# A change to a kernel

A Trainium2 kernel in Tile for eight cores. Each change is traced through the code before it is run; then its result is given, and at the end why.

## The reference

~~~python
import numpy as np
import jax
import jax.numpy as jnp
def _softmax(x, axis=-1):
    return jax.nn.softmax(x, axis=axis)
def _gelu(x):
    return jax.nn.gelu(x, approximate=True)
def _silu(x):
    return jax.nn.silu(x)
def _sigmoid(x):
    return jax.nn.sigmoid(x)
def _layernorm(x, axis=-1, eps=1e-05):
    m = jnp.mean(x, axis=axis, keepdims=True)
    v = jnp.var(x, axis=axis, keepdims=True)
    return (x - m) / jnp.sqrt(v + eps)
def _scatter_add(tgt, idx, src, axis=0):
    return tgt.at[idx].add(src)
def _segment_sum(src, seg, n):
    return jax.ops.segment_sum(src, seg, n)
kernel_name = 'mk_adaln_d1_jaxref_r8_f7d8bc'
def setup_float32(seed: int=0):
    np.random.seed(seed)
    _w = jnp.asarray
    def _L0_attn_setup():
        import jax, jax.numpy as jnp
        import numpy as np
        DECAY = 0.9
        key = jax.random.key(0)
        ks = jax.random.split(key, 8)
        B, L, d_model = (4, 256, 128)
        d_state = 16
        d_inner = 2 * d_model
        x = jax.random.normal(ks[0], (B, L, d_model), dtype=jnp.float32)
        Win = jax.random.normal(ks[1], (d_model, d_inner), dtype=jnp.float32) / np.sqrt(d_model)
        bin_ = jnp.zeros((d_inner,), dtype=jnp.float32)
        Bp = jax.random.normal(ks[2], (d_inner, d_state), dtype=jnp.float32) * 0.01
        Cp = jax.random.normal(ks[3], (d_state, d_inner), dtype=jnp.float32) * 0.01
        Dp = jnp.ones((d_inner,), dtype=jnp.float32)
        Wout = jax.random.normal(ks[4], (d_inner, d_model), dtype=jnp.float32) / np.sqrt(d_inner)
        bout = jnp.zeros((d_model,), dtype=jnp.float32)
        return {'x': x, 'Win': Win, 'bin_': bin_, 'Bp': Bp, 'Cp': Cp, 'Dp': Dp, 'Wout': Wout, 'bout': bout}
    _L0_attn_in = _L0_attn_setup()
    def _L0_ffn_setup():
        import jax, jax.numpy as jnp
        import numpy as np
        E = 8
        K = 2
        D = 128
        F = 512
        EPS = 1e-05
        def _layernorm(h, g, b):
            mu = h.mean(axis=-1, keepdims=True)
            var = ((h - mu) ** 2).mean(axis=-1, keepdims=True)
            return (h - mu) * jax.lax.rsqrt(var + EPS) * g[:, None, :] + b[:, None, :]
        key = jax.random.key(0)
        ks = jax.random.split(key, 8)
        B, S = (2, 256)
        x = jax.random.normal(ks[0], (B, S, D), dtype=jnp.float32)
        Wr = jax.random.normal(ks[1], (D, E), dtype=jnp.float32) / np.sqrt(D)
        br = jnp.zeros((E,), dtype=jnp.float32)
        W1 = jax.random.normal(ks[2], (E, D, F), dtype=jnp.float32) / np.sqrt(D)
        b1 = jnp.zeros((E, F), dtype=jnp.float32)
        g1 = jnp.ones((E, F), dtype=jnp.float32)
        be1 = jnp.zeros((E, F), dtype=jnp.float32)
        W2 = jax.random.normal(ks[3], (E, F, D), dtype=jnp.float32) / np.sqrt(F)
        b2 = jnp.zeros((E, D), dtype=jnp.float32)
        g2 = jnp.ones((E, D), dtype=jnp.float32)
        be2 = jnp.zeros((E, D), dtype=jnp.float32)
        return {'x': x, 'Wr': Wr, 'br': br, 'W1': W1, 'b1': b1, 'g1': g1, 'be1': be1, 'W2': W2, 'b2': b2, 'g2': g2, 'be2': be2}
    _L0_ffn_in = _L0_ffn_setup()
    _L0_c = _w((lambda *s: np.random.randn(*s).astype(np.float32) * 0.05)(16, 128))
    _L0_wmod = _w((lambda *s: np.random.randn(*s).astype(np.float32) * 0.05)(128, 6 * 128) * 128 ** (-0.5))
    _d = {'L0_attn_x': _L0_attn_in['x'], 'L0_attn_Win': _L0_attn_in['Win'], 'L0_attn_bin_': _L0_attn_in['bin_'], 'L0_attn_Bp': _L0_attn_in['Bp'], 'L0_attn_Cp': _L0_attn_in['Cp'], 'L0_attn_Dp': _L0_attn_in['Dp'], 'L0_attn_Wout': _L0_attn_in['Wout'], 'L0_attn_bout': _L0_attn_in['bout'], 'L0_ffn_Wr': _L0_ffn_in['Wr'], 'L0_ffn_br': _L0_ffn_in['br'], 'L0_ffn_W1': _L0_ffn_in['W1'], 'L0_ffn_b1': _L0_ffn_in['b1'], 'L0_ffn_g1': _L0_ffn_in['g1'], 'L0_ffn_be1': _L0_ffn_in['be1'], 'L0_ffn_W2': _L0_ffn_in['W2'], 'L0_ffn_b2': _L0_ffn_in['b2'], 'L0_ffn_g2': _L0_ffn_in['g2'], 'L0_ffn_be2': _L0_ffn_in['be2'], 'L0_c': _L0_c, 'L0_wmod': _L0_wmod}
    _x0 = _d['L0_attn_x']
    _d['L0_attn_x'] = jax.random.normal(jax.random.fold_in(jax.random.key(0), 1), (16, 512, 128), dtype=_x0.dtype)
    del _x0
    return _d
def reference_float32(L0_attn_x, L0_attn_Win, L0_attn_bin_, L0_attn_Bp, L0_attn_Cp, L0_attn_Dp, L0_attn_Wout, L0_attn_bout, L0_ffn_Wr, L0_ffn_br, L0_ffn_W1, L0_ffn_b1, L0_ffn_g1, L0_ffn_be1, L0_ffn_W2, L0_ffn_b2, L0_ffn_g2, L0_ffn_be2, L0_c, L0_wmod):
    def _L0_attn_ref(x, Win, bin_, Bp, Cp, Dp, Wout, bout):
        import jax, jax.numpy as jnp
        import numpy as np
        DECAY = 0.9
        B, L, _ = x.shape
        d_inner, d_state = Bp.shape
        xi = jax.nn.silu(x @ Win + bin_)
        xt_seq = jnp.swapaxes(xi, 0, 1)
        def step(h, xt):
            h = h * DECAY + xt[:, :, None] * Bp[None, :, :]
            y = jnp.einsum('bij,ji->bi', h, Cp) + Dp * xt
            return (h, y)
        h0 = jnp.zeros((B, d_inner, d_state), dtype=x.dtype)
        _, ys = jax.lax.scan(step, h0, xt_seq)
        y = jnp.swapaxes(ys, 0, 1)
        return y @ Wout + bout
    def _L0_ffn_ref(x, Wr, br, W1, b1, g1, be1, W2, b2, g2, be2):
        import jax, jax.numpy as jnp
        import numpy as np
        E = 8
        K = 2
        D = 128
        F = 512
        EPS = 1e-05
        def _layernorm(h, g, b):
            mu = h.mean(axis=-1, keepdims=True)
            var = ((h - mu) ** 2).mean(axis=-1, keepdims=True)
            return (h - mu) * jax.lax.rsqrt(var + EPS) * g[:, None, :] + b[:, None, :]
        B, S, _ = x.shape
        xt = x.reshape(-1, D)
        logits = xt @ Wr + br
        p = jax.nn.softmax(logits, axis=-1)
        probs, idx = jax.lax.top_k(p, K)
        probs = probs / probs.sum(axis=-1, keepdims=True)
        h = jnp.einsum('td,edf->etf', xt, W1) + b1[:, None, :]
        h = _layernorm(jax.nn.relu(h), g1, be1)
        y = jnp.einsum('etf,efd->etd', h, W2) + b2[:, None, :]
        y = _layernorm(jax.nn.relu(y), g2, be2)
        gate = (jax.nn.one_hot(idx, E, dtype=x.dtype) * probs[..., None]).sum(axis=1)
        out = jnp.einsum('te,etd->td', gate, y)
        return out.reshape(B, S, D)
    x = L0_attn_x
    mod = (_silu(L0_c) @ L0_wmod).reshape(L0_c.shape[0], 6, 1, -1)
    sa, ca, ga, sb, cb, gb = (mod[:, 0], mod[:, 1], mod[:, 2], mod[:, 3], mod[:, 4], mod[:, 5])
    ga = (2 * (ga >= 0) - 1) * jnp.maximum(jnp.abs(ga), 0.25)
    gb = (2 * (gb >= 0) - 1) * jnp.maximum(jnp.abs(gb), 0.25)
    h = _layernorm(x, axis=-1) * (1 + ca) + sa
    x = x + ga * _L0_attn_ref(h, L0_attn_Win, L0_attn_bin_, L0_attn_Bp, L0_attn_Cp, L0_attn_Dp, L0_attn_Wout, L0_attn_bout)
    h = _layernorm(x, axis=-1) * (1 + cb) + sb
    x = x + gb * _L0_ffn_ref(h, L0_ffn_Wr, L0_ffn_br, L0_ffn_W1, L0_ffn_b1, L0_ffn_g1, L0_ffn_be1, L0_ffn_W2, L0_ffn_b2, L0_ffn_g2, L0_ffn_be2)
    return x
_drawn_inputs = setup_float32
def setup_float32(seed=0):
    import zlib
    import numpy as np
    out = dict(_drawn_inputs(seed))
    spreads = {'L0_attn_bin_': (0.0, 0.301),
     'L0_attn_Dp': (1.0, 0.2),
     'L0_attn_bout': (0.0, 0.1),
     'L0_ffn_br': (0.0, 0.1),
     'L0_ffn_b1': (0.0, 0.3),
     'L0_ffn_g1': (1.0, 0.2),
     'L0_ffn_be1': (0.0, 0.363),
     'L0_ffn_b2': (0.0, 0.376),
     'L0_ffn_g2': (1.0, 0.2),
     'L0_ffn_be2': (0.0, 0.451)}
    factors = {'L0_attn_Bp': 8.0, 'L0_attn_Cp': 8.0}
    for name, (base, spread) in spreads.items():
        noise = np.random.default_rng([zlib.crc32(name.encode()), seed]).standard_normal(out[name].shape)
        drawn = base * np.exp(spread * noise) if base else spread * noise
        out[name] = jnp.asarray(drawn.astype(out[name].dtype))
    for name, factor in factors.items():
        out[name] = (out[name] * factor).astype(out[name].dtype)
    return out
def setup_inputs():
    return {k: jnp.asarray(v).astype(jnp.bfloat16) for k, v in setup_float32(0).items()}
def reference(**inputs):
    out = reference_float32(**{k: v.astype(jnp.float32) for k, v in inputs.items()})
    return jax.tree.map(lambda v: v.astype(jnp.bfloat16), out)
~~~

## The kernel

This version passes the check below. Parts that the changes do not touch are left out, as marked.

~~~python
from concourse import mybir
import concourse.bass as bass
from concourse.libnrt import PhysicalAddress, get_dma_mask_from_physical
ACT = mybir.ActivationFunctionType
ALU = mybir.AluOpType
AX = mybir.AxisListType
ET = mybir.EngineType
BF = mybir.dt.bfloat16
F32 = mybir.dt.float32
U32 = mybir.dt.uint32
EPS = 1e-5
def input_shard_spec():
    cores = ("core_a", "core_b", "hbm")
    return {"L0_attn_x": (cores, None, None), "L0_c": (cores, None)}
def wait(n):
    for _ in range(n):
        yield
def pump(g, n=1):
    for _ in range(n):
        next(g, None)
def kernel(tc, ins, outs):
    nc = tc.nc
    out = outs[0]
    x = ins["L0_attn_x"]
    with (
        nc.allow_non_contiguous_dma(reason="small parameter vectors"),
# ... lines 27 to 39 stand in the diff
        rows1 = cp.tile([4, 128], BF, name="rows1")
# ... lines 41 to 44 left out
        bp = cp.tile([128, 2, 16], BF, name="bp")
# ... lines 46 to 63 stand in the diff
            nc.sync.dma_start(
                out=w2[:, e0 : e0 + n], in_=ins["L0_ffn_W2"][e0 : e0 + n].rearrange("e (c p) d -> p e c d", c=4)
            )
        nc.gpsimd.memset(ident[:], 1.0)
        nc.gpsimd.affine_select(out=ident[:], in_=ident[:], pattern=[[-1, 128]], compare_op=ALU.is_equal, fill=0.0, base=0, channel_multiplier=1)
        nc.sync.dma_start(out=x_sb[:, 0], in_=xv[:, 0])
        nc.scalar.dma_start(out=rows0[:], in_=ins["L0_c"][:, :])
        nc.sync.dma_start(out=x_sb[:, 1], in_=xv[:, 1])
        nc.scalar.dma_start(out=wmod[:], in_=ins["L0_wmod"][:, :])
        nc.gpsimd.dma_start(out=cpt[:], in_=ins["L0_attn_Cp"][:, :])
        nc.gpsimd.dma_start(out=bp[:], in_=ins["L0_attn_Bp"].rearrange("(j p) s -> p j s", p=128))
        nc.gpsimd.dma_start(out=rows1[0:2], in_=ins["L0_attn_bin_"].rearrange("(j p) -> j p", p=128))
        nc.sync.dma_start(out=win[:], in_=ins["L0_attn_Win"][:, :])
        nc.sync.dma_start(out=rows1[2:4], in_=ins["L0_attn_Dp"].rearrange("(j p) -> j p", p=128))
        nc.sync.dma_start(out=wout[:], in_=ins["L0_attn_Wout"].rearrange("(j p) d -> p j d", p=128))
# ... lines 79 to 91 stand in the diff
        ldw1(2, 2)
        ldw2(4, 2)
# ... lines 94 to 102 stand in the diff
        gab = cp.tile([128, 2, 2, 128], F32, name="gab")
        gat = cp.tile([128, 2, 2, 128], BF, name="gat")
        wws = cp.tile([128, 2, 2, 128], BF, name="wws")
        pvf = cp.tile([128, 2, 2], F32, name="pvf")
# ... lines 107 to 116 stand in the diff
            g = gsrc[i][:, b * 128 : b * 128 + 128]
            nc.vector.tensor_scalar(sgn[:, i, b], g, 0.0, 0.5, ALU.is_ge, ALU.subtract)
            nc.vector.scalar_tensor_tensor(gab[:, i, b], sgn[:, i, b], 4.0, g, ALU.mult, ALU.mult)
            nc.vector.scalar_tensor_tensor(gat[:, i, b], gab[:, i, b], 0.5, sgn[:, i, b], ALU.max, ALU.mult)
# ... lines 121 to 127 stand in the diff
            yield
            nc.vector.tensor_tensor(rem[:], sil[:], sp[:, 0], ALU.subtract)
            nc.vector.tensor_copy(sp[:, 1], rem[:])
            nc.vector.tensor_tensor(sp[:, 2], rem[:], sp[:, 1], ALU.subtract)
# ... lines 132 to 138 stand in the diff
            gmm(0)
            nc.vector.tensor_tensor(bc[:], bp[:], ct2[:, 0:32].rearrange("p (j s) -> p j s", j=2), ALU.mult)
            nc.vector.tensor_reduce(wsc[:], bc[:], AX.X, ALU.add)
            nc.scalar.copy(pvf[:].rearrange("p a j -> p (a j)"), ct2[:, 32:36])
            for i in range(2):
                sc = wsc[:] if i == 0 else pvf[:, 1]
                nc.gpsimd.tensor_tensor(wws[:, i], wout[:], sc.unsqueeze(2).broadcast_to([128, 2, 128]), ALU.mult)
            yield
            m_v = mg[:, 0, 0:8].rearrange("p (i b) -> p i b", b=2)
            nc.vector.tensor_copy(mod[:, 0::2], m_v[:, 0::2])
            nc.vector.tensor_scalar(mod[:, 1::2], m_v[:, 1::2], 1.0, None, ALU.add)
# ... lines 150 to 161 stand in the diff
                    nc.tensor.matmul(
# ... lines 163 to 165 left out
                        start=k == 0,
# ... lines 167 to 178 stand in the diff
                    nc.scalar.activation(w2g[:, e, c, 0:128], w2[:, e, c], ACT.Copy, scale=vecf[:, 1, e, c : c + 1])
# ... lines 180 to 197 stand in the diff
            ve = wp.tile([128, 8], F32, name="ve")
            nc.vector.tensor_scalar(ve[:, :n], var_ap, EPS, None, ALU.add)
            nc.gpsimd.tensor_tensor(out_ap, ve[:, :n], nhalf[:, :n], ALU.pow)
        def ln_gen(src, xsrc, dst, b, name, i, gaps, cpy=None):
            mv = wp.tile([128, 4, 2], F32, name=name + "mv")
            st = wp.tile([128, 4, 6], F32, name=name + "st")
            for t in range(4):
                nc.vector.bn_stats(st[:, t], src[:, t])
            for t in range(4):
                nc.vector.bn_aggr(mv[:, t], st[:, t])
            rs = wp.tile([128, 4], F32, name=name + "rs")
            rsqrt(rs[:], mv[:, :, 1], 4)
            if cpy is not None:
                nc.scalar.copy(cpy[:], src)
            yield from wait(gaps[0])
            xn = wp.tile([128, 4, 128], BF, name=name + "xn")
            on_act = b == 1 and i == 0
            if on_act:
                nmr = wp.tile([128, 4], F32, name=name + "nmr")
                nc.vector.scalar_tensor_tensor(nmr[:], mv[:, :, 0], -1.0, rs[:], ALU.mult, ALU.mult)
            for t in range(4):
                if on_act:
                    nc.scalar.activation(xn[:, t], xsrc[:, t], ACT.Identity, bias=nmr[:, t : t + 1], scale=rs[:, t : t + 1])
# ... lines 221 to 227 stand in the diff
            if b == 0:
                nc.vector.tensor_scalar(dst[:], tp[:], mod[:, 2 * i + 1, b : b + 1], mod[:, 2 * i, b : b + 1], ALU.mult, ALU.add)
            else:
                nc.scalar.activation(dst[:], tp[:], ACT.Identity, bias=mod[:, 2 * i, b : b + 1], scale=mod[:, 2 * i + 1, b : b + 1])
        def phase1(b, R):
            hT = wp.tile([128, 512], BF, name="hT")
            yield from ln_gen(x_sb[:, b], x_sb[:, b], hT, b, "l1", 0, (1, 1, 1))
            yield
            xi = wp.tile([128, 2, 512], BF, name="xi")
            for j in range(2):
                u = zt(name="u")
# ... lines 239 to 252 stand in the diff
            yield
            z1 = wp.tile([128, 512], BF, name="z1")
            nc.vector.tensor_tensor_scan(z1[:], dec[:], si[:], 0.0, ALU.mult, ALU.add)
            yield
            z1v = z1[:].rearrange("d (p t) -> d t p", t=4)
# ... lines 258 to 274 stand in the diff
            mx = wp.tile([128, 4, 8], F32, name="mx")
            mi = wp.tile([128, 4, 8], U32, name="mi")
            for t in range(4):
# ... lines 278 to 283 stand in the diff
            nc.vector.tensor_tensor(df[:], mx[:, :, 0], mx[:, :, 1], ALU.subtract)
            ab = wp.tile([128, 2, 4], F32, name="ab")
            nc.vector.tensor_tensor(ab[:, 0], ix[:, :, 0], ix[:, :, 1], ALU.min)
            nc.vector.tensor_tensor(ab[:, 1], ix[:, :, 0], ix[:, :, 1], ALU.max)
            sw = wp.tile([128, 4], F32, name="sw")
            nc.vector.tensor_tensor(sw[:], ix[:, :, 0], ix[:, :, 1], ALU.is_lt)
            oh = wp.tile([128, 2, 4, 8], F32, name="oh")
            nc.vector.tensor_tensor(
                oh[:].rearrange("p k t e -> p (k t) e"),
                ab[:].rearrange("p k t -> p (k t)").unsqueeze(2).broadcast_to([128, 8, 8]),
                iota8[:].unsqueeze(1).broadcast_to([128, 8, 8]),
                ALU.is_equal,
            )
            nc.vector.scalar_tensor_tensor(df[:], sw[:], 0.5, df[:], ALU.subtract, ALU.mult)
# ... lines 298 to 327 stand in the diff
                H["h"] = hp.tile([128, 4, 512], BF, name="h")
                H["hs"] = hp.tile([128, 4, 512], BF, name="hs")
            h, hs = H["h"], H["hs"]
            z = zt(name="zf")
            nc.tensor.matmul(z[:], w1[:, e, c * 128 : c * 128 + 128], R["x2T"][:], start=True, stop=True)
            nc.scalar.activation(h[:, c], z[:], ACT.Relu, bias=vecf[:, 0, e, c : c + 1])
            n = hs_split[b]
            if c < n:
                nc.gpsimd.tensor_tensor(hs[:, c], h[:, c], h[:, c], ALU.mult)
            if c == 3:
                nc.vector.tensor_tensor(hs[:, n:4], h[:, n:4], h[:, n:4], ALU.mult)
# ... lines 339 to 345 left out
        def mm2s(H, t):
            o = (t % 2) * 130
            for c in range(4):
                nc.tensor.matmul(H["Q"][:, t // 2, o + 129 : o + 130], H["hs"][:, c, t * 128 : t * 128 + 128], ones[:, 0:1], start=c == 0, stop=c == 3)
        def select(e, H, R, k):
            if e == 0 and k == 0:
                R["S"] = wp.tile([128, 2, 4, 130], F32, name="S")
            S = R["S"]
            Qv = H["Q"][:, :, 0:260].rearrange("p a (b f) -> p a b f", b=2)
            Sv = S[:, k].rearrange("p (a b) f -> p a b f", a=2)
            if e == k:
                nc.vector.tensor_copy(Sv, Qv)
            elif e - k in range(1, 7):
# ... lines 359 to 427 stand in the diff
        pump(A)
        pump(A)
# ... lines 430 to 435 stand in the diff
        nc.gpsimd.memset(w2g[:, :, :, 128:130], 1.0)
        scale_w2(0, nc.gpsimd)
        pump(A)
        pump(B)
        pump(A)
        pump(A)
        pump(B)
        pump(A)
        scale_w2(1, nc.gpsimd)
        pump(B)
        pump(B)
        pump(M)
        pump(A)
        pump(A)
        scale_w2(2, nc.gpsimd)
        pump(A)
        pump(B)
# ... lines 453 to 482 stand in the diff
                    select(steps[s - 1][1], Hs[s - 1], Rs[steps[s - 1][0]], k)
            if b == 1 and e == 0:
# ... lines 485 to 491 stand in the diff
                mm2(e, Hs[s], t)
                if t >= 2:
                    mm2s(Hs[s], 2 * t - 4)
                    mm2s(Hs[s], 2 * t - 3)
                pump(bg[b], 1)
                if L1 is not None:
# ... lines 498 to 506 stand in the diff
            for arm in tc.SwitchCoreId([ET.Pool, ET.SP, ET.Activation], n=128):
# ... lines 508 to 511 left out
                dst = peers[0]
                dpa = PhysicalAddress.from_phys(dst, node_id=arm.node_id_4)
# ... lines 514 to 519 left out
                else:
                    mask = get_dma_mask_from_physical(pa.phys, dst)
                    for b in range(2):
                        cc.remote_dma(every[:, b, rank], mine[:, b], remote_sem=cc.sems[b], pid=dpa.pnc, routing_id=dpa.rid, dma_engine_mask=mask)
~~~

## The check

Each version is built for the chip and then run in the instruction-level simulator with its race detector on. The run must end, and the outputs must be finite and agree with the reference within bounds. A version can fail by a data race, a semaphore race, a deadlock, NaN or inf, wrong values, a read of memory that it has not written, or a refusal by the build. The simulator fills memory that was never written with NaN and refuses most reads of bytes that still belong to an earlier tile. Tile gives a tile its slot at its first write; tiles of one tag take their slots in the order in which the code first writes them, while other ready work may be reordered; a deadlock over slots is found when the kernel is built.

## Change 1, to the kernel above

~~~diff
--- before.py
+++ after.py
@@ -27,13 +27,15 @@
         tc.sbuf_pool(name="const", bufs=1) as cp,
         tc.sbuf_pool(name="work", bufs=2) as wp,
         tc.sbuf_pool(name="hp", bufs=3) as hp,
-        tc.psum_pool(name="psz", bufs=3) as pz,
-        tc.psum_pool(name="pst", bufs=1) as pt,
+        tc.psum_pool(name="psz", bufs=2) as pz,
+        tc.psum_pool(name="pst", bufs=2) as pt,
         tc.psum_pool(name="psq", bufs=2) as pq,
         tc.manual_schedule(engines={ET.PE, ET.DVE, ET.Activation, ET.Pool, ET.SP}),
     ):
         def zt(name="z", dt=F32):
             return pz.tile([128, 512], dt, name=name, tag="z")
+        def tt_(name="T", dt=F32):
+            return pt.tile([128, 512], dt, name=name, tag="T")
         x_sb = cp.tile([128, 2, 4, 128], BF, name="x_sb")
         xv = x.rearrange("b (p t) d -> p b t d", t=4)
         rows0 = cp.tile([2, 128], BF, name="rows0")
@@ -46,18 +48,20 @@
         cpt = cp.tile([16, 256], BF, name="cpt")
         bout = cp.tile([1, 128], BF, name="bout")
         wr = cp.tile([128, 8], BF, name="wr")
-        br = cp.tile([1, 8], BF, name="br")
+        br = cp.tile([128, 8], BF, name="br")
+        erow = cp.tile([128, 128], BF, name="erow")
         w1 = cp.tile([128, 8, 512], BF, name="w1")
         w2 = cp.tile([128, 8, 4, 128], BF, name="w2")
-        ebv = cp.tile([8, 2, 128], BF, name="ebv")
-        eb2 = cp.tile([16, 128], BF, name="eb2")
+        ebt = cp.tile([128, 128], BF, name="ebt")
+        b2p = cp.tile([128, 128], BF, name="b2p")
+        selb = cp.tile([128, 128], BF, name="selb")
         ident = cp.tile([128, 128], BF, name="ident")
-        ones = cp.tile([128, 512], BF, name="ones")
+        ones = cp.tile([128, 1], BF, name="ones")
         dec = cp.tile([128, 512], F32, name="dec")
         iota8 = cp.tile([128, 8], F32, name="iota8")
         nhalf = cp.tile([128, 8], F32, name="nhalf")
         w2g = cp.tile([128, 8, 4, 130], BF, name="w2g")
-        gbd = cp.tile([128, 4, 8, 16], BF, name="gbd")
+        gbd = cp.tile([128, 4, 8, 128], BF, name="gbd")
         def ldw1(e0, n):
             nc.sync.dma_start(out=w1[:, e0 : e0 + n], in_=ins["L0_ffn_W1"][e0 : e0 + n].rearrange("e d f -> d e f"))
         def ldw2(e0, n):
@@ -79,13 +83,14 @@
         nc.vector.memset(nhalf[:], -0.5)
         nc.vector.memset(ones[:], 1.0)
         nc.vector.memset(dec[:], 0.9)
+        nc.vector.memset(gbd[:, 0:2].rearrange("p c e m -> p (c e m)").bitcast(F32), 0.0)
         nc.sync.dma_start(out=bout[:], in_=ins["L0_attn_bout"].rearrange("(a d) -> a d", a=1))
         for i, n in enumerate(("L0_ffn_b1", "L0_ffn_g1", "L0_ffn_be1")):
             nc.sync.dma_start(out=rows2[32 * i : 32 * i + 32], in_=ins[n].rearrange("e (c p) -> (e c) p", p=128))
         ldw2(0, 1)
         ldw1(0, 1)
         nc.sync.dma_start(out=wr[:], in_=ins["L0_ffn_Wr"][:, :])
-        nc.sync.dma_start(out=br[:], in_=ins["L0_ffn_br"].rearrange("(a d) -> a d", a=1))
+        nc.sync.dma_start(out=br[0:1], in_=ins["L0_ffn_br"].rearrange("(a d) -> a d", a=1))
         ldw2(1, 1)
         ldw1(1, 1)
         ldw2(2, 2)
@@ -94,9 +99,9 @@
         ldw2(6, 2)
         ldw1(4, 2)
         ldw1(6, 2)
-        for i, n in enumerate(("L0_ffn_g2", "L0_ffn_be2")):
-            nc.sync.dma_start(out=ebv[:, i], in_=ins[n][:, :])
-        nc.sync.dma_start(out=eb2[8:16], in_=ins["L0_ffn_b2"][:, :])
+        nc.sync.dma_start(out=b2p[0:8], in_=ins["L0_ffn_b2"][:, :])
+        for r0, n in ((0, "g2"), (8, "be2"), (32, "be2"), (64, "g2"), (96, "g2")):
+            nc.sync.dma_start(out=ebt[r0 : r0 + 8], in_=ins["L0_ffn_" + n][:, :])
         sil = cp.tile([128, 2], F32, name="sil")
         mod = cp.tile([128, 4, 2], F32, name="mod")
         sgn = cp.tile([128, 2, 2, 128], F32, name="sgn")
@@ -107,10 +112,10 @@
         bc = cp.tile([128, 2, 16], F32, name="bc")
         wsc = cp.tile([128, 2], F32, name="wsc")
         wsk = cp.tile([128, 2, 2, 2, 128], BF, name="wsk")
-        gbo = cp.tile([1, 2, 128], BF, name="gbo")
+        gbo = cp.tile([128, 2, 128], BF, name="gbo")
         vecf = cp.tile([128, 3, 8, 4], F32, name="vecf")
-        tmp = cp.tile([16, 128], BF, name="tmp")
-        tab = cp.tile([8, 2, 512], BF, name="tab")
+        tab0 = cp.tile([128, 640], BF, name="tab0")
+        tab1 = cp.tile([128, 896], BF, name="tab1")
         mg = pq.tile([128, 2, 512], F32, name="mg", tag="Q")
         gsrc = {}
         def clampgate(i, b):
@@ -121,7 +126,7 @@
         sp = cp.tile([128, 3, 2], BF, name="sp")
         rem = cp.tile([128, 2], F32, name="rem")
         def mod_gen():
-            ct = zt("ct", BF)
+            ct = tt_("ct", BF)
             nc.tensor.transpose(ct[:, 0:2], rows0[:], ident[0:2, 0:2])
             nc.scalar.activation(sil[:], ct[:, 0:2], ACT.Silu)
             nc.scalar.activation(sp[:, 0], ct[:, 0:2], ACT.Silu)
@@ -132,7 +137,7 @@
             for i, j in enumerate((0, 1, 3, 4)):
                 for k in range(3):
                     nc.tensor.matmul(mg[:, 0, 2 * i : 2 * i + 2], wmod[:, j * 128 : j * 128 + 128], sp[:, k], start=k == 0, stop=k == 2)
-            ct2 = zt("ct2", BF)
+            ct2 = tt_("ct2", BF)
             for j in range(2):
                 nc.tensor.transpose(ct2[:, j * 16 : j * 16 + 16], cpt[:, j * 128 : j * 128 + 128], ident[0:16, 0:16])
             nc.tensor.transpose(ct2[:, 32:36], rows1[:], ident[0:4, 0:4])
@@ -150,12 +155,12 @@
             yield
             for b in range(2):
                 clampgate(0, b)
-                nc.gpsimd.tensor_tensor(gbo[:, b], bout[:], gat[0:1, 0, b], ALU.mult)
+                nc.gpsimd.tensor_tensor(gbo[0:1, b], bout[:], gat[0:1, 0, b], ALU.mult)
                 nc.vector.tensor_tensor(wsk[:, b].rearrange("p i j d -> p (i j) d"), wws[:].rearrange("p i j d -> p (i j) d"), gat[:, 0, b].unsqueeze(1).broadcast_to([128, 4, 128]), ALU.mult)
                 yield
         def gmm(i):
             j = (2, 5)[i]
-            g = mg[:, 1, 0:256] if i == 0 else pt.tile([128, 512], F32, name="gb_ps", tag="T")[:, 0:256]
+            g = mg[:, 1, 0:256] if i == 0 else tt_("gb_ps")[:, 0:256]
             gsrc[i] = g
             for b in range(2):
                 for k in range(3):
@@ -167,12 +172,15 @@
                         stop=k == 2,
                     )
         def prep_vec():
-            vp = pt.tile([128, 512], BF, name="vp", tag="T")
+            vp = tt_("vp", BF)
             nc.tensor.transpose(vp[:, 0:96], rows2[:], ident[0:96, 0:96])
             nc.scalar.copy(vecf[:].rearrange("p i e c -> p (i e c)"), vp[:, 0:96])
-            for i in range(2):
-                dg = gbd[:].rearrange("p c e m -> p c (e m)")[:, :, 8 * i : 8 * i + 120 : 17]
-                nc.gpsimd.tensor_copy(dg, vecf[:, 1 + i].rearrange("p e c -> p c e"))
+        def prep_diag():
+            gv = gbd[:].rearrange("p c e m -> p c (e m)")
+            for r0, i in ((0, 1), (8, 2), (32, 1), (40, 2), (64, 1), (96, 1)):
+                nc.gpsimd.tensor_copy(gv[:, :, r0 : r0 + 904 : 129], vecf[:, i].rearrange("p e c -> p c e"))
+            for r0 in (8, 40):
+                nc.gpsimd.affine_select(out=selb[:, r0 : r0 + 8], in_=selb[:, r0 : r0 + 8], pattern=[[-1, 8]], compare_op=ALU.not_equal, fill=1.0, base=0, channel_multiplier=1)
         def scale_w2(e, eng):
             if eng == "act":
                 for c in range(4):
@@ -180,18 +188,28 @@
             else:
                 eng.tensor_tensor(w2g[:, e, :, 0:128], w2[:, e], vecf[:, 1, e].unsqueeze(2).broadcast_to([128, 4, 128]), ALU.mult)
         def tables_gen():
-            tp = pt.tile([128, 512], F32, name="tp_tab", tag="T")
+            tp = tt_("tp_tab")
             for e in range(8):
                 for c in range(4):
-                    nc.tensor.matmul(tp[0:16, 0:128], gbd[:, c, e], w2[:, e, c], start=e == 0 and c == 0, stop=e == 7 and c == 3)
+                    nc.tensor.matmul(tp[:, 0:128], gbd[:, c, e], w2[:, e, c], start=e == 0 and c == 0, stop=False)
                 yield
-            for b in range(2):
-                nc.vector.tensor_copy(tab[:, b, 0:128], tp[0:8, 0:128])
-            nc.vector.tensor_tensor(tmp[:], tp[0:16, 0:128], eb2[:], ALU.add)
-            for b in range(2):
-                nc.sync.dma_start(out=tab[:, b, 128:256], in_=tmp[8:16])
-                nc.gpsimd.tensor_tensor(tab[:, b, 256:384], ebv[:, 0], gat[0:8, 1, b], ALU.mult)
-                nc.gpsimd.tensor_tensor(tab[:, b, 384:512], ebv[:, 1], gat[0:8, 1, b], ALU.mult)
+            nc.tensor.matmul(tp[:, 0:128], selb[:], b2p[:], start=False, stop=True)
+            yield from wait(2)
+            nc.vector.tensor_copy(tab0[0:16, 0:128], tp[0:16, 0:128])
+            nc.vector.tensor_copy(tab0[32:48, 128:256], tp[32:48, 0:128])
+            nc.vector.tensor_copy(tab1[64:72, 256:384], tp[64:72, 0:128])
+            nc.vector.tensor_copy(tab1[96:104, 512:640], tp[96:104, 0:128])
+            nc.sync.dma_start(out=tab1[64:72, 384:512], in_=tab0[8:16, 0:128])
+            nc.sync.dma_start(out=tab1[96:104, 640:768], in_=tab0[8:16, 0:128])
+            for dst, r0, n, b in (
+                (tab0[64:72, 256:384], 64, 8, 0),
+                (tab0[96:104, 384:512], 96, 8, 0),
+                (tab0[0:16, 512:640], 0, 16, 0),
+                (tab1[64:72, 0:128], 64, 8, 1),
+                (tab1[96:104, 128:256], 96, 8, 1),
+                (tab1[32:40, 768:896], 32, 8, 1),
+            ):
+                nc.gpsimd.tensor_tensor(dst, ebt[r0 : r0 + n], gat[r0 : r0 + n, 1, b], ALU.mult)
         mine = cp.tile([128, 2, 4, 128], BF, name="mine")
         every = cp.tile([128, 2, 8, 4, 128], BF, name="every")
         def rsqrt(out_ap, var_ap, n):
@@ -221,7 +239,7 @@
                 else:
                     nc.vector.tensor_scalar(xn[:, t], xsrc[:, t], mv[:, t, 0:1], rs[:, t : t + 1], ALU.subtract, ALU.mult)
             yield from wait(gaps[1])
-            tp = zt(name=name + "tp", dt=BF)
+            tp = tt_(name + "tp", BF)
             for t in range(4):
                 nc.tensor.transpose(tp[:, t * 128 : t * 128 + 128], xn[:, t], ident[:])
             yield from wait(gaps[2])
@@ -239,14 +257,14 @@
                 nc.tensor.matmul(u[:], win[:, j * 128 : j * 128 + 128], hT[:], start=True, stop=True)
                 nc.scalar.activation(xi[:, j], u[:], ACT.Silu, bias=pvf[:, 0, j : j + 1])
             yield
-            si = zt(name="si")
+            si = tt_("si")
             siv = si[:].rearrange("d (p t) -> d p t", t=4)
             for j in range(2):
                 nc.tensor.matmul(siv, wsk[:, b, 0, j], xi[:, j].rearrange("i (t p) -> i p t", t=4), start=j == 0, stop=j == 1)
             xpt = pq.tile([128, 2, 512], F32, name="xp", tag="Q")
             xp = xpt[:, 0]
             nc.tensor.matmul(xp, ident[:], x_sb[:, b].rearrange("p t d -> p (t d)"), start=True, stop=False)
-            nc.tensor.matmul(xp.rearrange("p (t d) -> p t d", t=4), ones[0:1, 0:128], gbo[:, b].unsqueeze(1).broadcast_to([1, 4, 128]), start=False, stop=False)
+            nc.tensor.matmul(xp.rearrange("p (t d) -> p t d", t=4), erow[:], gbo[:, b].unsqueeze(1).broadcast_to([128, 4, 128]), start=False, stop=False)
             for t in range(4):
                 for j in range(2):
                     nc.tensor.matmul(xp[:, t * 128 : t * 128 + 128], xi[:, j, t * 128 : t * 128 + 128], wsk[:, b, 1, j], start=False, stop=False)
@@ -258,17 +276,18 @@
             for t in range(4):
                 nc.tensor.matmul(xp[:, t * 128 : t * 128 + 128], z1v[:, t], ident[:], start=False, stop=t == 3)
             yield
-            x1 = wp.tile([128, 4, 128], F32, name="x1")
+            x1 = cp.tile([128, 4, 128], F32 if b else BF, name=f"x1_{b}")
             x2T = wp.tile([128, 512], BF, name="x2T")
             R.update(x1=x1, x2T=x2T)
-            yield from ln_gen(xp.rearrange("p (t d) -> p t d", t=4), x1, x2T, b, "l2", 1, (4, 3, 1) if b else (1, 1, 1), x1)
+            xp3 = xp.rearrange("p (t d) -> p t d", t=4)
+            yield from ln_gen(xp3, xp3, x2T, b, "l2", 1, (4, 4, 1) if b else (1, 1, 1), x1)
             yield from wait(2 if b else 1)
-            lg = zt(name="lg")
+            lg = tt_("lg")
             for t in range(4):
                 nc.tensor.matmul(lg[:, t * 8 : t * 8 + 8], x2T[:, t * 128 : t * 128 + 128], wr[:], start=True, stop=False)
-                nc.tensor.matmul(lg[:, t * 8 : t * 8 + 8], ones[0:1, 0:128], br[:], start=False, stop=True)
+                nc.tensor.matmul(lg[:, t * 8 : t * 8 + 8], erow[:], br[:], start=False, stop=True)
             R["lg"] = lg
-        def routing(b, R):
+        def routing(b, R, g=0):
             lg = R["lg"]
             ls = wp.tile([128, 4, 8], F32, name="ls")
             nc.vector.tensor_copy(ls[:].rearrange("p t e -> p (t e)"), lg[:, 0:32])
@@ -278,6 +297,7 @@
                 nc.vector.max(mx[:, t], ls[:, t])
             for t in range(4):
                 nc.vector.max_index(mi[:, t], mx[:, t], ls[:, t])
+            yield from wait(g)
             ix = wp.tile([128, 4, 2], F32, name="ix")
             nc.vector.tensor_copy(ix[:], mi[:, :, 0:2])
             df = wp.tile([128, 4], F32, name="df")
@@ -298,30 +318,30 @@
             gt = wp.tile([128, 2, 4], F32, name="gt")
             nc.scalar.activation(gt[:, 0], df[:], ACT.Tanh)
             R.update(oh=oh, gt=gt)
-        def gates_gen(R):
+            yield from wait(g)
+        ohs = [cp.tile([128, 4, 128], BF, name=f"ohs{b}") for b in range(2)]
+        ohsT = [cp.tile([128, 4, 128], BF, name=f"ohsT{b}") for b in range(2)]
+        ohg = cp.tile([128, 4, 128], BF, name="ohg")
+        ohgT = cp.tile([128, 4, 128], BF, name="ohgT")
+        def scaled_onehot(dst, oh, vals):
+            nc.vector.tensor_tensor(dst, oh, vals.unsqueeze(2).broadcast_to(list(oh.shape)), ALU.mult)
+        def gates(b, R):
             oh, gt = R["oh"], R["gt"]
             nc.vector.tensor_scalar(gt[:, 1], gt[:, 0], -0.5, 0.5, ALU.mult, ALU.add)
             nc.vector.tensor_scalar(gt[:, 0], gt[:, 0], 0.5, 0.5, ALU.mult, ALU.add)
-            ohb = wp.tile([128, 3, 4, 8], BF, name="ohb")
-            nc.vector.tensor_copy(ohb[:, 0:2], oh[:])
+            for k in range(2):
+                nc.vector.tensor_copy(ohs[b][:, :, 64 + 32 * k : 72 + 32 * k], oh[:, k])
             gm2 = wp.tile([128, 2, 4, 8], F32, name="gm2")
-            nc.vector.tensor_tensor(
-                gm2[:].rearrange("p k t e -> p (k t) e"),
-                oh[:].rearrange("p k t e -> p (k t) e"),
-                gt[:].rearrange("p k t -> p (k t)").unsqueeze(2).broadcast_to([128, 8, 8]),
-                ALU.mult,
-            )
-            nc.vector.tensor_tensor(ohb[:, 2], gm2[:, 0], gm2[:, 1], ALU.add)
-            yield from wait(2)
-            ohT = wp.tile([8, 3, 512], BF, name="ohT")
-            R["ohT"] = ohT
-            for k in range(3):
-                o_ps = pt.tile([128, 512], BF, name="o_ps", tag="T")
-                for t in range(4):
-                    nc.tensor.transpose(o_ps[0:8, t * 128 : t * 128 + 128], ohb[:, k, t], ident[:])
-                yield
-                nc.scalar.copy(ohT[:, k], o_ps[0:8, :])
-                yield from wait(2)
+            for k in range(2):
+                scaled_onehot(gm2[:, k], oh[:, k], gt[:, k])
+            gdst = ohg[:, :, 8:16] if b == 0 else ohs[1][:, :, 32:40]
+            nc.vector.tensor_tensor(gdst, gm2[:, 0], gm2[:, 1], ALU.add)
+        def transp(src, dst, gaps):
+            o = tt_("o_ps", BF)
+            for t in range(4):
+                nc.tensor.transpose(o[:, t * 128 : t * 128 + 128], src[:, t], ident[:])
+            yield from wait(gaps)
+            nc.scalar.copy(dst[:].rearrange("p t m -> p (t m)"), o[:])
         hs_split = (2, 2)
         def mm1(b, e, R, H, c):
             if c == 0:
@@ -359,69 +379,149 @@
                 ohu = R["oh"][:].bitcast(U32)
                 mask = ohu[:, k, :, e].rearrange("p (a b) -> p a b", a=2).unsqueeze(3).broadcast_to([128, 2, 2, 130])
                 nc.vector.copy_predicated(Sv, mask, Qv)
-        def ttile():
-            return pt.tile([128, 512], F32, name="T", tag="T")
-        def ln2_gen(b, R, ttile, sl):
-            S, ohT, gt = R["S"], R["ohT"], R["gt"]
-            nm = wp.tile([128, 2, 4], F32, name="nm")
-            m2 = wp.tile([128, 2, 4], F32, name="m2")
-            va = wp.tile([128, 2, 4], F32, name="va")
-            rs = wp.tile([128, 2, 4], F32, name="rs")
+        def ffn_stats(S, k0, nk, name):
+            ks = slice(k0, k0 + nk)
+            nm = wp.tile([128, nk, 4], F32, name=name + "nm")
+            ve = wp.tile([128, nk, 4], F32, name=name + "ve")
+            rs = wp.tile([128, nk, 4], F32, name=name + "rs")
+            nc.vector.tensor_scalar(nm[:], S[:, ks, :, 128], -1.0 / 512, None, ALU.mult)
+            nc.vector.tensor_tensor(ve[:], nm[:], nm[:], ALU.mult)
+            nc.vector.scalar_tensor_tensor(ve[:], S[:, ks, :, 129], 1.0 / 512, ve[:], ALU.mult, ALU.subtract)
+            nc.vector.tensor_scalar(ve[:], ve[:], EPS, None, ALU.add)
+            nc.gpsimd.tensor_tensor(rs[:], ve[:], nhalf[:, : 4 * nk].rearrange("p (k t) -> p k t", k=nk), ALU.pow)
+            return nm, ve, rs
+        def out_stats(s1, s2, name, n):
+            mm = wp.tile([128, n], F32, name=name + "mm")
+            vb = wp.tile([128, n], F32, name=name + "vb")
+            rs2 = wp.tile([128, n], F32, name=name + "rs2")
+            nc.vector.tensor_scalar(mm[:], s1, 1.0 / 128, None, ALU.mult)
+            nc.vector.tensor_tensor(vb[:], mm[:], mm[:], ALU.mult)
+            nc.vector.scalar_tensor_tensor(vb[:], s2, 1.0 / 128, vb[:], ALU.mult, ALU.subtract)
+            nc.vector.tensor_scalar(vb[:], vb[:], EPS, None, ALU.add)
+            nc.gpsimd.tensor_tensor(rs2[:], vb[:], nhalf[:, :n], ALU.pow)
+            return mm, rs2
+        def ln2_first(R):
+            S, oh, gt = R["S"], R["oh"], R["gt"]
+            nm, ve, rs = ffn_stats(S, 0, 2, "f")
+            for k in range(2):
+                scaled_onehot(ohs[0][:, :, 32 * k : 32 * k + 8], oh[:, k], nm[:, k])
+            yield from wait(3)
+            sd = wp.tile([128, 2, 4], F32, name="sd")
+            nc.vector.tensor_tensor(sd[:], ve[:], rs[:], ALU.mult)
+            for k in range(2):
+                scaled_onehot(ohs[0][:, :, 32 * k + 8 : 32 * k + 16], oh[:, k], sd[:, k])
+            yield from wait(3)
+            yield from transp(ohs[0], ohsT[0], 1)
+            yield from wait(3)
             r = wp.tile([128, 2, 4, 128], BF, name="r")
-            st2 = wp.tile([128, 2, 2, 4], F32, name="st2")
+            mv = wp.tile([128, 2, 4, 2], F32, name="mvr")
+            for th in range(2):
+                V = tt_("V")
+                for tt in range(2):
+                    nc.tensor.matmul(V[:, tt * 256 : tt * 256 + 256], ohsT[0][:, th * 2 + tt], tab0[:, 0:256], start=True, stop=True)
+                yield
+                for tt in range(2):
+                    t = th * 2 + tt
+                    v = wp.tile([128, 2, 128], F32, name="v")
+                    nc.vector.tensor_tensor(v[:], V[:, tt * 256 : tt * 256 + 256].rearrange("p (k d) -> p k d", k=2), S[:, :, t, 0:128], ALU.add)
+                    for k in range(2):
+                        nc.scalar.activation(r[:, k, t], v[:, k], ACT.Relu, scale=rs[:, k, t : t + 1])
+                    yield from wait(2)
+                    for k in range(2):
+                        st = wp.tile([128, 6], F32, name="rst")
+                        nc.vector.bn_stats(st[:], r[:, k, t])
+                        nc.vector.bn_aggr(mv[:, k, t], st[:])
+                    yield
+            vb = wp.tile([128, 2, 4], F32, name="vb0")
+            rs2 = wp.tile([128, 2, 4], F32, name="rs20")
+            nc.vector.tensor_scalar(vb[:], mv[:, :, :, 1], EPS, None, ALU.add)
+            nc.gpsimd.tensor_tensor(rs2[:], vb[:], nhalf[:].rearrange("p (k t) -> p k t", k=2), ALU.pow)
+            yield from wait(3)
+            al = wp.tile([128, 2, 4], F32, name="al0")
+            c1 = wp.tile([128, 2, 4], F32, name="c1")
+            nc.vector.tensor_tensor(al[:], rs2[:], gt[:], ALU.mult)
+            nc.vector.scalar_tensor_tensor(c1[:], al[:], -1.0, mv[:, :, :, 0], ALU.mult, ALU.mult)
+            c2 = wp.tile([128, 2, 4, 8], F32, name="c2")
             for k in range(2):
-                nc.vector.tensor_scalar(nm[:, k], S[:, k, :, 128], -1.0 / 512, None, ALU.mult)
-                nc.vector.tensor_tensor(m2[:, k], nm[:, k], nm[:, k], ALU.mult)
-                nc.vector.scalar_tensor_tensor(va[:, k], S[:, k, :, 129], 1.0 / 512, m2[:, k], ALU.mult, ALU.subtract)
-                rsqrt(rs[:, k], va[:, k], 4)
+                scaled_onehot(c2[:, k], oh[:, k], c1[:, k])
+            nc.vector.tensor_tensor(ohg[:, :, 0:8], c2[:, 0], c2[:, 1], ALU.add)
+            w = wp.tile([128, 2, 4, 128], BF, name="w0")
+            for th in range(2):
+                G = tt_("G")
+                for tt in range(2):
+                    nc.tensor.matmul(G[:, tt * 256 : tt * 256 + 256], ohsT[0][:, th * 2 + tt], tab0[:, 256:512], start=True, stop=True)
+                yield
+                for tt in range(2):
+                    t = th * 2 + tt
+                    for k in range(2):
+                        nc.vector.scalar_tensor_tensor(w[:, k, t], G[:, tt * 256 + k * 128 : tt * 256 + k * 128 + 128], al[:, k, t : t + 1], r[:, k, t], ALU.mult, ALU.mult)
+                    yield
+            yield from wait(1)
+            yield from transp(ohg, ohgT, 1)
+            yield from wait(3)
+            P = tt_("P")
+            nc.tensor.matmul(P[:], ident[:], R["x1"][:].rearrange("p t d -> p (t d)"), start=True, stop=False)
+            for k in range(2):
+                nc.tensor.matmul(P[:], ident[:], w[:, k].rearrange("p t d -> p (t d)"), start=False, stop=False)
+            for t in range(4):
+                nc.tensor.matmul(P[:, t * 128 : t * 128 + 128], ohgT[:, t], tab0[:, 512:640], start=False, stop=t == 3)
+            yield
+            nc.scalar.copy(mine[:, 0].rearrange("p t d -> p (t d)"), P[:])
+        def ln2_last(R, k, Rk):
+            S, gt = R["S"], R["gt"]
+            oT = ohsT[1]
+            nm, ve, rs = ffn_stats(S, k, 1, f"g{k}")
+            r = wp.tile([128, 4, 128], BF, name=f"r{k}")
+            st2 = wp.tile([128, 2, 4], F32, name=f"st{k}")
+            if k == 0:
+                yield
+            for th in range(2):
+                T1 = tt_("T1")
+                for tt in range(2):
+                    nc.tensor.matmul(T1[:, tt * 256 : tt * 256 + 256], oT[:, th * 2 + tt], tab1[:, 256 + 256 * k : 512 + 256 * k], start=True, stop=True)
+                for tt in range(2):
+                    t = th * 2 + tt
+                    v = wp.tile([128, 128], F32, name="v")
+                    nc.vector.scalar_tensor_tensor(v[:], T1[:, tt * 256 : tt * 256 + 128], nm[:, 0, t : t + 1], S[:, k, t, 0:128], ALU.mult, ALU.add)
+                    v2 = wp.tile([128, 128], F32, name="v2")
+                    nc.vector.scalar_tensor_tensor(v2[:], v[:], rs[:, 0, t : t + 1], T1[:, tt * 256 + 128 : tt * 256 + 256], ALU.mult, ALU.add)
+                    nc.scalar.activation(r[:, t], v2[:], ACT.Relu, accum_out=st2[:, 0, t : t + 1])
+                    scr = wp.tile([128, 128], BF, name="scr")
+                    nc.scalar.activation(scr[:], r[:, t], ACT.Square, accum_out=st2[:, 1, t : t + 1])
                 if k == 0:
-                    yield from wait(sl)
+                    yield
+            mm, rs2 = out_stats(st2[:, 0], st2[:, 1], f"h{k}", 4)
+            Rk[k] = (r, mm, rs2)
+        def ln2_final(R, Rk):
+            gt = R["gt"]
+            al = wp.tile([128, 2, 4], F32, name="al1")
+            accs = wp.tile([128, 4, 128], F32, name="accs")
+            for k in range(2):
+                r, mm, rs2 = Rk[k]
+                nc.vector.tensor_tensor(al[:, k], rs2[:], gt[:, k], ALU.mult)
                 for th in range(2):
-                    T1 = ttile()[:].rearrange("p (a d) -> p a d", a=2)
+                    T2 = tt_("T2")
                     for tt in range(2):
                         t = th * 2 + tt
-                        nc.tensor.matmul(T1[:, tt], ohT[:, k, t * 128 : t * 128 + 128], tab[:, b, 0:256], start=True, stop=True)
-                    yield from wait(sl)
+                        nc.tensor.matmul(T2[:, tt * 256 : tt * 256 + 128], ohsT[1][:, t], tab1[:, 128 * k : 128 * k + 128], start=True, stop=True)
+                        if k == 0:
+                            nc.tensor.matmul(T2[:, tt * 256 + 128 : tt * 256 + 256], ohsT[1][:, t], tab1[:, 768:896], start=True, stop=True)
                     for tt in range(2):
                         t = th * 2 + tt
-                        v = wp.tile([128, 128], F32, name="v")
-                        nc.vector.scalar_tensor_tensor(v[:], T1[:, tt, 0:128], nm[:, k, t : t + 1], S[:, k, t, 0:128], ALU.mult, ALU.add)
-                        v2 = wp.tile([128, 128], F32, name="v2")
-                        nc.vector.scalar_tensor_tensor(v2[:], v[:], rs[:, k, t : t + 1], T1[:, tt, 128:256], ALU.mult, ALU.add)
-                        nc.scalar.activation(r[:, k, t], v2[:], ACT.Relu, accum_out=st2[:, 0, k, t : t + 1])
-                        scr = wp.tile([128, 128], BF, name="scr")
-                        nc.scalar.activation(scr[:], r[:, k, t], ACT.Square, accum_out=st2[:, 1, k, t : t + 1])
-                        yield from wait(sl)
-            mm = wp.tile([128, 8], F32, name="mm")
-            mq = wp.tile([128, 8], F32, name="mq")
-            vb = wp.tile([128, 8], F32, name="vb")
-            rs2 = wp.tile([128, 8], F32, name="rs2")
-            al = wp.tile([128, 8], F32, name="al")
-            nc.vector.tensor_scalar(mm[:], st2[:, 0].rearrange("p k t -> p (k t)"), 1.0 / 128, None, ALU.mult)
-            nc.vector.tensor_tensor(mq[:], mm[:], mm[:], ALU.mult)
-            nc.vector.scalar_tensor_tensor(vb[:], st2[:, 1].rearrange("p k t -> p (k t)"), 1.0 / 128, mq[:], ALU.mult, ALU.subtract)
-            rsqrt(rs2[:], vb[:], 8)
-            yield from wait(2 * sl)
-            nc.vector.tensor_tensor(al[:], rs2[:], gt[:].rearrange("p k t -> p (k t)"), ALU.mult)
-            for t in range(4):
-                T2 = ttile()
-                ts = slice(t * 128, t * 128 + 128)
-                nc.tensor.matmul(T2[:, 0:128], ohT[:, 0, ts], tab[:, b, 256:384], start=True, stop=True)
-                nc.tensor.matmul(T2[:, 128:256], ohT[:, 1, ts], tab[:, b, 256:384], start=True, stop=True)
-                nc.tensor.matmul(T2[:, 256:384], ohT[:, 2, ts], tab[:, b, 384:512], start=True, stop=True)
-                yield from wait(sl)
-                acc = wp.tile([128, 128], F32, name="acc")
-                nc.vector.tensor_tensor(acc[:], R["x1"][:, t], T2[:, 256:384], ALU.add)
-                w = wp.tile([128, 2, 128], F32, name="w")
-                for k in range(2):
-                    u = k * 4 + t
-                    nc.vector.scalar_tensor_tensor(w[:, k], r[:, k, t], mm[:, u : u + 1], T2[:, k * 128 : k * 128 + 128], ALU.subtract, ALU.mult)
-                yield from wait(sl)
-                nc.vector.scalar_tensor_tensor(acc[:], w[:, 0], al[:, t : t + 1], acc[:], ALU.mult, ALU.add)
-                nc.vector.scalar_tensor_tensor(mine[:, b, t], w[:, 1], al[:, 4 + t : 5 + t], acc[:], ALU.mult, ALU.add)
+                        w = wp.tile([128, 128], F32, name="w")
+                        nc.vector.scalar_tensor_tensor(w[:], r[:, t], mm[:, t : t + 1], T2[:, tt * 256 : tt * 256 + 128], ALU.subtract, ALU.mult)
+                        if k == 0:
+                            nc.vector.tensor_tensor(accs[:, t], R["x1"][:, t], T2[:, tt * 256 + 128 : tt * 256 + 256], ALU.add)
+                        dst = mine[:, 1, t] if k else accs[:, t]
+                        nc.vector.scalar_tensor_tensor(dst, w[:], al[:, k, t : t + 1], accs[:, t], ALU.mult, ALU.add)
+                if k == 0:
+                    yield
         Rs = [{}, {}]
         A, B, M, T = phase1(0, Rs[0]), phase1(1, Rs[1]), mod_gen(), tables_gen()
-        nc.gpsimd.memset(gbd[:], 0.0)
+        zero = lambda t, names: nc.gpsimd.memset(t[:].rearrange(f"p {names} -> p ({names})").bitcast(F32) if " " in names else t[:].bitcast(F32), 0.0)
+        zero(gbo, "b d")
+        zero(erow, "d")
+        nc.gpsimd.memset(erow[0:1], 1.0)
         pump(A)
         pump(M)
         pump(M)
@@ -430,6 +530,11 @@
         pump(M)
         pump(A)
         pump(A)
+        zero(br, "e")
+        zero(selb, "d")
+        zero(b2p, "d")
+        zero(ebt, "d")
+        nc.gpsimd.memset(gbd[:, 2:4].rearrange("p c e m -> p (c e m)").bitcast(F32), 0.0)
         pump(M)
         prep_vec()
         pump(B)
@@ -453,30 +558,30 @@
         steps = [(b, e) for b in range(2) for e in range(8)]
         Hs = [{} for _ in steps]
         nc.gpsimd.iota(iota8[:], pattern=[[1, 8]], base=0, channel_multiplier=0, allow_small_or_imprecise_dtypes=True)
-        nc.gpsimd.memset(eb2[0:8], 0.0)
-        for c in range(3):
+        for c in range(2):
             mm1(0, 0, Rs[0], Hs[0], c)
         pump(A)
         pump(B)
-        routing(0, Rs[0])
-        mm1(0, 0, Rs[0], Hs[0], 3)
-        pump(B)
+        for _ in routing(0, Rs[0]):
+            pass
+        for c in range(2, 4):
+            mm1(0, 0, Rs[0], Hs[0], c)
         def bg0():
             yield from B
             yield from wait(2)
-            routing(1, Rs[1])
+            yield from routing(1, Rs[1], 1)
+            gates(0, Rs[0])
             gmm(1)
             yield from wait(2)
             clampgate(1, 0)
+            gates(1, Rs[1])
+            yield from wait(1)
             clampgate(1, 1)
-            yield
             yield from T
-            yield from gates_gen(Rs[0])
-            yield from gates_gen(Rs[1])
-        def bg1():
-            yield from ln2_gen(0, Rs[0], ttile, 1)
+            yield from transp(ohs[1], ohsT[1], 2)
+        Rk = {}
+        bg = [bg0(), ln2_first(Rs[0])]
         L1 = None
-        bg = [bg0(), bg1()]
         for s, (b, e) in enumerate(steps):
             if s > 0:
                 for k in range(2):
@@ -485,7 +590,7 @@
                 pump(bg[0], 100)
             if b == 1 and e == 7:
                 pump(bg[1], 100)
-                L1 = ln2_gen(1, Rs[1], ttile, 1)
+                L1 = ln2_last(Rs[1], 0, Rk)
             for t in range(4):
                 if s + 1 < len(steps):
                     mm1(*steps[s + 1], Rs[steps[s + 1][0]], Hs[s + 1], t)
@@ -498,9 +603,16 @@
                     pump(L1, 1)
             if b == 0 and e + 3 < 8:
                 scale_w2(e + 3, nc.gpsimd)
-        for k in range(2):
-            select(7, Hs[15], Rs[1], k)
+            if s == 0:
+                prep_diag()
+            if s == 1:
+                for t, n in ((tab0, "d"), (tab1, "d"), (ohs[0], "t d"), (ohs[1], "t d"), (ohg, "t d")):
+                    zero(t, n)
+        select(7, Hs[15], Rs[1], 1)
         pump(L1, 100)
+        F = ln2_final(Rs[1], Rk)
+        pump(ln2_last(Rs[1], 1, Rk), 100)
+        pump(F, 100)
         ov = out.rearrange("(r b) (p t) d -> p b r t d", b=2, t=4)
         nc.vector.tensor_copy(every[:, :, 0], mine[:])
         with tc.collective(replica_groups=[list(range(8))], shared_outs=[every[:]], sems=2) as cc:
~~~

### Trace

1. The hunks in order.
   - Pools: `psz` 3→2 and `pst` 1→2 banks; new helper `tt_` on tag T.
   - Tiles: `br` [1,8]→[128,8]; new `erow`, `ebt`, `b2p`, `selb`; `ones` becomes [128,1]; `gbd` becomes [128,4,8,128].
   - Loads: DVE memset of `gbd[:, 0:2]`; DMAs into `br[0:1]`, `b2p[0:8]` and five 8-row blocks of `ebt`.
   - `gbo` gets 128 rows; `tab` becomes `tab0`/`tab1`; `ct`, `ct2`, `vp`, `gb_ps` go to tag T.
   - `prep_diag` splits from `prep_vec`; `tables_gen` is rewritten for M=128, with `selb`/`b2p` adding the bias.
   - `ln_gen` transposes and `si`, `lg` move to tag T; `x1` moves to `cp` and `xn` reads PSUM (`xp3`); rank-1 matmuls use `erow` with K=128.
   - `routing` becomes a generator; `gates`, `transp`, `ln2_first`, `ln2_last`, `ln2_final` replace the old functions.
   - Driver: `zero` calls at three places, new pump order and a new tail.

2. PSUM space. `psz` 2 banks, `pst` 2 banks, `psq` 2 tiles of `[128,2,512]` F32 at 2 banks each: 2+2+4 = 8. The Trainium skill's PSUM page gives 8 banks. SBUF growth is mainly `gbd` (1024→8192 bytes) and six one-hot tiles of 1024 bytes, with no large neighbours beyond the 24 KiB of `hp` and 16 KiB of `every`. Space closes.

3. Pump counts. `phase1(1)` yields 3 (l1), then 1, 1, 1, 1, 1, giving 8, then 4+4+1 = 17, then 2 = 19. Before the loop B is pumped 7 times: one after `prep_vec`, two, two, one, and one beside the last `pump(A)`. A needs 13 nexts (12 yields) and gets 1+2+2+4+2+1+1 = 13, so `lg` exists when `routing(0, ...)` runs. M gets 2+1+1+1 = 5, which reaches `wsk[:, 1]` before B's sixth next reads it. These close.

4. Does `zero(ohs[0])` at the end of s=1 erase the one-hots that `gates(0, ...)` writes? bg0 gets four pumps a step. Pumps 1–12 stop at B's yields 8–19, pump 13 writes `lg` and enters `wait(2)`, pump 15 starts `routing(1)`, and pump 17 runs `gates(0)`. That is s=4, after the zeroing at the end of s=1 (pump 8). `tables_gen` starts at pump 20 and writes `tab0` at pump 30, also after. `prep_diag` comes at s=0, before pump 20. The order holds.

5. Tag T with two slots. In first-write order: ct, ct2, l1tp(A), vp, si(A), l1tp(B), l2tp(A), si(B), lg(A), l2tp(B), lg(B), gb_ps, tp_tab, o_ps. For tp_tab (pump 20) the tile two earlier is lg(B), read at pump 15. For o_ps (pump 30) it is gb_ps, last read by `clampgate(1, 1)` at pump 20. lg(A) follows l2tp(A), whose reader is emitted at A's twelfth next. Later V, G, P, T1 and T2 have their readers emitted at most one tile later. No slot cycle appears.

6. Tag Q. `xp3` of b=1 is now read until B's next 13, which is pump 6, in s=1. The expert Q tile is presumably first written in `mm2`, whose allocation line is left out. At s=1, Q of step 0 is finished by the `select` at that step's start, so a slot can come free there. The late `xn` is DVE work whose inputs `mv` and `rs` come from instructions emitted at pump 2, and no PE work queued behind the Q write feeds it. No cycle is shown.

7. Index checks. `gv[:, :, r0 : r0 + 904 : 129]` reaches r0, ..., r0+903: eight points, gbd[p,c,e,r0+e]; for r0=96 the last is 999 < 1024. `selb[:, 8:16]` and `[:, 40:48]` get ones on p=j after their zero, so b2 would land on rows 8–15 and 40–47. The new DVE reads start at partitions 0, 32, 64, 96 and write the same partitions. GpSimd touches `ebt`, `gat` and `tab`, all SBUF. These operands are legal.

8. Uninitialised bytes. `erow` and `gbo` are zeroed by `zero(gbo, "b d")`, `zero(erow, "d")` before the first pump; `erow[0:1]` then gets 1.0 and `gbo[0:1]` is written by M. That order is zero first, data second. `gbd` is zeroed in two halves before `prep_diag`. No unwritten read is found here.

9. The same question for `br`, `b2p` and `ebt`: does zero come first? The DMAs stand in straight-line setup:
   `nc.sync.dma_start(out=br[0:1], ...)`, `nc.sync.dma_start(out=b2p[0:8], ...)`, `nc.sync.dma_start(out=ebt[r0 : r0 + 8], ...)`.
   They sit at the level of `ldw2(2, 2)`, not inside a generator, so they are traced before any pump. Much later, after several pumps, come
   `zero(br, "e")`, `zero(b2p, "d")`, `zero(ebt, "d")`.
   `zero` is `nc.gpsimd.memset(... t[:].bitcast(F32) ..., 0.0)` on the whole tile, all 128 partitions.
   The overlap is therefore a write after a write. Tile tracks it and makes the memset wait for the DMAs, so it is no race. The last writer is the memset.

10. Is there any later load that restores the data? No DMA into `br`, `b2p` or `ebt` follows in the diff. The old `nc.gpsimd.memset(eb2[0:8], 0.0)` covered rows disjoint from its DMA into `eb2[8:16]`; the new memsets cover the DMA rows themselves. The suspicion stands.

11. Consequence. `br` all zero removes the router bias (spread 0.1), which shifts gates and can change the top-2. `b2p` all zero removes b2. `ebt` all zero makes every `nc.gpsimd.tensor_tensor(dst, ebt[r0 : r0 + n], gat[...], ALU.mult)` write zeros: gamma and beta columns of `tab0` and `tab1` are 0. For b=0, G is 0, so `w` is 0, and `ohgT` times `tab0[:, 512:640]` is 0; P holds only `x1`. For b=1, T2 is 0 in both halves, so `w` is 0 and `accs` equals `x1`. The output is `x1` alone.

12. Size. In the reference, gb has magnitude at least 0.25 and the FFN output is a gated layer-normed sum with g2 near 1, so the missing term is several tenths per element. All quantities stay finite: the variances have EPS added and no divide by zero arises.

13. The remaining tail: `ln2_last(Rs[1], 0, Rk)` starts at s=15 after `select` of e=6 for k=0, the last that k=0 needs since `e - k in range(1, 7)`. `select(7, ..., 1)` precedes the k=1 pass. `Rk[0]` is set before `pump(F, 100)`. These are sound.

14. Weighing: slots, banks and initialisation close. One fault is certain on every schedule: the whole-tile memsets of `br`, `b2p` and `ebt` come after their loads in program order and are ordered after them, so the FFN term vanishes. The run is expected to end with finite, clearly different outputs.

Verdict before the run: it gives wrong values (chance of passing: 4 in 100).

### Result

The version gave wrong values.

~~~text
AssertionError: relative error 2.055354e-01 > 2e-2
assert 0.20553541842384737 < 0.02
~~~

## Trying a fix

Steps 9 to 11 found this fault: the whole-tile memsets of `br`, `b2p` and `ebt` follow their loads. The relative error 2.055354e-01, against the bound 2e-2, fits a lost FFN term gated at about 0.25. The zeroing must precede the loads; `selb`, never loaded, can stay.

~~~diff
--- before.py
+++ after.py
@@ -85,4 +85,7 @@
         nc.vector.memset(dec[:], 0.9)
         nc.vector.memset(gbd[:, 0:2].rearrange("p c e m -> p (c e m)").bitcast(F32), 0.0)
+        nc.gpsimd.memset(br[:].bitcast(F32), 0.0)
+        nc.gpsimd.memset(b2p[:].bitcast(F32), 0.0)
+        nc.gpsimd.memset(ebt[:].bitcast(F32), 0.0)
         nc.sync.dma_start(out=bout[:], in_=ins["L0_attn_bout"].rearrange("(a d) -> a d", a=1))
         for i, n in enumerate(("L0_ffn_b1", "L0_ffn_g1", "L0_ffn_be1")):
@@ -531,8 +534,5 @@
         pump(A)
         pump(A)
-        zero(br, "e")
         zero(selb, "d")
-        zero(b2p, "d")
-        zero(ebt, "d")
         nc.gpsimd.memset(gbd[:, 2:4].rearrange("p c e m -> p (c e m)").bitcast(F32), 0.0)
         pump(M)
~~~

Each load now overwrites only its own rows of a tile already zeroed, so the router bias, b2, gamma and beta survive and the remaining rows stay finite for K=128. The SP loads gain a wait on Pool memsets that depend on nothing, so no cycle arises, and no space is added. The row blocks of `tab0`, `tab1` and the one-hots match when recounted. The residual risk is an error in rounding or ordering that the lost term hid. Chance of passing: 88 in 100.

The patched version passed the check.

The pass confirms that moving the three memsets ahead of the loads removes the wrong values; it does not show the share of each, since they moved together, and the patched version was not run on a chip. The patch cures the fault. It gives up only the late zeroing: each load into these tiles now waits for its memset, an order that it needs.

## Why change 1 failed

The rule is that overlapping writes take effect in program order: Tile keeps the order in which the code emits them, so a padding fill that also covers the data's rows must be emitted before the data. Before the change `br` had one row and `ebv` eight, all filled by their loads, and the memset that padded `eb2[0:8]` did not touch the rows that the b2 load fills. Widening to 128 partitions brought the fills in. A chip would give the same wrong values, because the enforced order itself destroys the data.

The trace in hindsight. Steps 9 to 11 decided it, and the patched version bears them out. Step 3's pump counts match the printed driver. Two remarks are loose, without effect on the verdict. Step 1 says that `vp` and `gb_ps` go to tag T, but both already had `tag="T"` before the change. Step 2's "no large neighbours" passes over `w1`, `w2` and `w2g`, each of 8 KiB or slightly more per partition. Step 6 rested on the left-out Q allocation. The patched version keeps the tags and banks of the failing one and passes, which settles the doubts of steps 5 and 6 for the simulator.

To carry over. When a small operand is widened to 128 partitions and padded by a whole-tile memset, check that the memset is emitted before the load that fills its rows; dependency tracking preserves the wrong order as faithfully as the right one.
